# A change to a kernel

A Trainium2 kernel in Tile. Each change is traced through the code before it is run; then its result is given, and at the end why.

## The inputs

From the reference program:

~~~python
kernel_name = 'mk_pixart_seq_d1_seqx_r4_5fe24f'
~~~

The reference program's inputs, by name, type and shape:

~~~text
x: float32 [16, 256, 256]
cond_1024: float32 [16, 256]
ctx_1024: float32 [16, 256, 256]
L0_xcond_W_mod: float32 [256, 1536]
L0_xcond_b_mod: float32 [1536]
L0_xcond_W_qkv: float32 [256, 768]
L0_xcond_b_qkv: float32 [768]
L0_xcond_W_proj: float32 [256, 256]
L0_xcond_b_proj: float32 [256]
L0_xcond_W_qc: float32 [256, 256]
L0_xcond_b_qc: float32 [256]
L0_xcond_W_kvc: float32 [256, 512]
L0_xcond_b_kvc: float32 [512]
L0_xcond_W_cproj: float32 [256, 256]
L0_xcond_b_cproj: float32 [256]
L0_xcond_W_mlp1: float32 [256, 1024]
L0_xcond_b_mlp1: float32 [1024]
L0_xcond_W_mlp2: float32 [1024, 256]
L0_xcond_b_mlp2: float32 [256]
~~~

## The kernel

This version passes the check below.

~~~python
from collections import defaultdict
from itertools import islice, zip_longest
from contextlib import ExitStack
import concourse.bass as bass
import concourse.tile as tile
from concourse import mybir
from concourse.masks import make_identity
from concourse._compat import with_exitstack
F32 = mybir.dt.float32
F32R = mybir.dt.float32r
AF = mybir.ActivationFunctionType
ALU = mybir.AluOpType
AX = mybir.AxisListType
P = 128
EPS = 1e-6
@with_exitstack
def pixart_block(
    ctx: ExitStack,
    tc: tile.TileContext,
    x, cond, ctxt,
    W_mod, b_mod, W_qkv, W_proj, b_proj, W_qc, W_kvc,
    W_cproj, b_cproj, W_mlp1, W_mlp2, b_mlp2, bias_rows,
    out,
):
    nc = tc.nc
    B, N, H = x.shape
    NH = 16
    HD = H // NH
    SCALE = HD ** -0.5
    NT = N // P
    KC = H // P
    MLP = W_mlp1.shape[1]
    NF = MLP // P
    class InOrder:
        def __init__(self, eng, on):
            self.eng, self.on = eng, on
        def __getattr__(self, op):
            f = getattr(self.eng, op)
            def issue(*a, **k):
                i = f(*a, **k)
                return tc.keep_in_program_order(i) if self.on else i
            return issue
    E_ = {'M': ((-17, -12, -10, -1, 1), (0, 3, 4, 7, 9), (8, 11, 13, 15)), 'CUT': 8, 'LN': {'s': 'pool', 'c': 'pool', 'q': 'pool'}, 'ON': (1, 1, 1), 'L0': -16, 'L1': 1, 'S0': -7, 'A0': 0, 'T0': 1, 'H': (7, 11, 14, 15), 'S1': 5, 'A1': 7, 'L2': 9, 'T1': 9, 'S2': 32, 'AP': 23, 'DV': (0, 1), 'HP': (1, 0), 'BZ': {}, 'AV': {1: [(1, 2), (1, 3)], 9: [(0, 0), (0, 1)]}, 'AHEAD': (0, 0, 0, 0, 0, 2), 'W1P': [(-9, 1), (-8, 1), (-7, 1), (-6, 1), (-5, 1), (-5, 5), (-4, 1), (-4, 3), (-4, 5), (-3, 1), (-3, 3), (-3, 5), (-2, 1)], 'W2P': [(-4, 7), (-3, 0), (-3, 4), (-3, 6), (-3, 7), (-2, 2), (-2, 4), (-2, 6), (-1, 0), (-1, 1)], 'XP': 1, 'IL': 1, 'MF': 0, 'SH': 4, 'RAMP': 1, 'HA': 1, 'MP': 16, 'W': (7, 1, 0, 0), 'PRE': 'z0qp z0kp load rest ld2 one0 silu b12 brow L0a turn L0b b4 L0d scale T0t sc1 hik lok T0h T0l b4 shift b4 hiq L1a L1b bk loq K0a K0b K0x0 K0x1 K0y0p K0y1p L1d T1t K0l T1h K0l0 K0l1 Q0a Q0m bq Q0h Q0x0 Q0y0p Q0x1 Q0y1p T1l Q0l Q0l0 Q0l1 z1kp z1qp K1a K1b hiv lov Q1a Q1b K1x0 K1x1 K1y0 K1y1 K1l K1l0 K1l1 Q1x0 Q1x1 Q1y0 Q1y1 Q1l Q1l0 Q1l1 L2a L2b L2c V0a V0b bv b5 ld3', 'SL': {(-1, 0): 'V1a', (-1, 1): 'T2t T2h T2p vone z2kp z2qp', (-1, 2): 'V1b', (-1, 3): 'rest', (-1,4): 'M0 rest one1 ld4', (-1, 5): 'K2a L3a', (-1, 6): 'K2m L3b L3p L3c', (-1, 7): 'd3 one2 rest', (0, 0): 'd6 rest', (0, 1): 'rest', (0, 2): 'd3', (0, 4): 'rest', (1, 0): 'rest', (1, 2): 'rest', (1, 4): 'rest', (30, 0): 'd3', (30, 1): 'd2', (30, 2): 'd3', (30, 5): 'd3', (31, 1): 'd2'}}
    PE = InOrder(nc.tensor, True)
    ACT, DVE, POOL, SP = (InOrder(e, True) for e in (nc.scalar, nc.vector, nc.gpsimd, nc.sync))
    const = ctx.enter_context(tc.tile_pool(name="const", bufs=1))
    work = ctx.enter_context(tc.tile_pool(name="work", bufs=2))
    dram = ctx.enter_context(tc.tile_pool(name="dram", bufs=2, space=bass.MemoryType.DRAM))
    psum = ctx.enter_context(tc.tile_pool(name="psum", bufs=2, space=bass.MemoryType.PSUM))
    LONG, SHORT = "gen", "tr"
    ps_turn = [0]
    def ps_gen(name, tag=None):
        if tag is None and ps_turn[0] is not None:
            ps_turn[0] ^= 1
            tag = (SHORT, LONG)[ps_turn[0]]
        tag = tag or SHORT
        return psum.tile([P, 512], F32, tag=tag, name=name, bufs=2)
    wz = const.tile([P, P], F32, name="wz")
    DVE.memset(wz, 0.0)
    ident = const.tile([P, P], F32, name="ident")
    make_identity(nc, ident)
    mhalf = const.tile([P, 2], F32, name="mhalf")
    POOL.memset(mhalf, -0.5)
    big = [const.tile([P, 2, 8, N], F32R, name=f"big{i}") for i in range(3)]
    vts = [const.tile([P, NT, NH, 32], F32, name=f"v{i}") for i in range(3)]
    wself = const.tile([P, 16, H], F32R, name="wself")
    ones = const.tile([8, N], F32, name="ones")
    DVE.memset(ones, 1.0)
    BMOD, BQKV, BQC, BKVC, BM1 = 0, 12, 18, 20, 24
    ct_ = work.tile([B, 2, H], F32, tag="qkh", name="c_sb", bufs=3)
    c_sb, th = ct_[:, 0], ct_[:, 1]
    SP.dma_start(c_sb, cond)
    X = {}
    def tok(ap, b):
        return ap[b].rearrange("(t p) h -> p t h", p=P)
    def load_x(b):
        X[b] = work.tile([P, NT, H], F32, tag="x", name=f"x_{b}", bufs=5)
        SP.dma_start(X[b], tok(x, b))
    brow = const.tile([32, P], F32, name="brow")
    def stage(w_ap, c0, name, tag="pt", bufs=5, t=None, q=SP):
        if t is None:
            t = work.tile([P, KC, H], F32, tag=tag, name=name, bufs=bufs)
        q.dma_start(t, w_ap[:, c0:c0 + H].rearrange("(k p) c -> p k c", p=P))
        return t
    def split(hi, lo, src, eng=POOL, hp=0):
        (DVE, POOL, ACT)[E_['HP'][hp]].tensor_copy(hi, src) if E_['HP'][hp] < 2 else ACT.copy(hi, src)
        eng.tensor_tensor(lo, src, hi, ALU.subtract)
    def wtile(name, c):
        return [const.tile([P, KC, c], F32R, name=f"{name}{s}") for s in ("h", "l")]
    Wq, Wk, Wv, Wp = [[wself[:, 4 * i:4 * i + 2], wself[:, 4 * i + 2:4 * i + 4]] for i in range(4)]
    Wqc = wtile("wqc", H)
    Wkc, Wvc, Wcp = wtile("wkc", H), wtile("wvc", H), wtile("wcp", H)
    cpT = const.tile([P, 12, B], F32, name="cpT")
    bqkv = const.tile([P, 6, B], F32, name="bqkv")
    sc1 = const.tile([P, 2, 2, B], F32, name="sc1")
    bT = const.tile([P, 32], F32, name="bT")
    sT = const.tile([P, KC, B], F32, name="sT")
    cb = const.tile([P, H], F32, name="cb")
    gd = dram.tile([B, 4, H], F32, name="gd", bufs=1)
    cd = dram.tile([1, H], F32, name="cd", bufs=1)
    st = psum.tile([P, 2, 512], F32, tag="st", name="st", bufs=1)
    sp = psum.tile([P, 2, 512], F32, tag="s", name="s", bufs=1)
    spots = []
    def cols(dst, src, rhs, bias, name):
        pst = st[:, len(spots) % 2, 2 * B * len(spots):]
        spots.append(name)
        n = 0
        for w in src:
            for t in range(w.shape[2] // P):
                for k in range(KC):
                    PE.matmul(pst[:, n * B:(n + 1) * B], w[:, k, t * P:(t + 1) * P], rhs[:, k],
                              start=(k == 0), stop=(k == KC - 1))
                n += 1
        DVE.tensor_tensor(dst, pst[:, :n * B].rearrange("p (n b) -> p n b", b=B),
                          bias.unsqueeze(2).to_broadcast([P, n, B]), ALU.add)
    def cols_wide(dst, w, lhs, bias, name):
        row = work.tile([B, H], F32, tag="xg", name=f"row_{name}")
        pst = ps_gen(f"ps_{name}")
        for k in range(KC):
            PE.matmul(pst[:B, :H], lhs[:, k], w[:, k], start=(k == 0), stop=(k == KC - 1))
        ACT.copy(row, pst[:B, :H])
        yield
        pst = ps_gen(f"psc_{name}")
        for n in range(KC):
            PE.transpose(pst[:, n * B:(n + 1) * B], row[:, n * P:(n + 1) * P], ident[:B, :B])
        DVE.tensor_tensor(dst, pst[:, :KC * B].rearrange("p (n b) -> p n b", b=B),
                          bias.unsqueeze(2).to_broadcast([P, KC, B]), ALU.add)
    def busy(n, where):
        for _ in range(n):
            PE.matmul(where[:, :P], wz, wz, start=True, stop=True)
    ts = [work.tile([P, 2, KC, H], F32, tag="pt", name=f"wf{i}", bufs=5) for i in range(3)]
    wm0, wm1, wk, wq, wv = (ts[i // 2][:, i % 2] for i in range(5))
    dummy = const.tile([P, 2], F32, name="dummy")
    def f_load():
        X[0] = work.tile([P, NT, H], F32, tag="x", name="x_0", bufs=5)
        ACT.dma_start(X[0], tok(x, 0))
        stage(W_mod, H, "", t=wm1)
        SP.dma_start(brow, bias_rows)
        stage(W_qkv, H, "", t=wk)
        stage(W_mod, 0, "", t=wm0)
        stage(W_qkv, 0, "", t=wq)
        load_x(1)
        stage(W_qkv, 2 * H, "", t=wv)
    def f_silu():
        ACT.activation(dummy, mhalf, AF.Tanh)
        ACT.activation(th, c_sb, AF.Tanh, scale=0.5)
        DVE.scalar_tensor_tensor(th, th, 1.0, c_sb, ALU.add, ALU.mult)
    def f_turn():
        pst = st[:, 1, 480:]
        for k in range(KC):
            PE.transpose(pst[:, k * B:(k + 1) * B], th[:, k * P:(k + 1) * P], ident[:B, :B])
        ACT.mul(sT.rearrange("p k b -> p (k b)"), pst[:, :KC * B], 0.5)
    def f_brow():
        pst = sp[:, 1, :32]
        PE.transpose(pst[:, :32], brow, ident[:32, :32])
        ACT.copy(bT, pst[:, :32])
    def f_scale():
        cols(cpT[:, 2:4], [wm1], sT, bT[:, BMOD + 2:BMOD + 4], "scale")
    def f_sc1():
        DVE.tensor_scalar(sc1[:, 0], cpT[:, 2:4], 1.0, None, ALU.add)
    def f_shift():
        cols(cpT[:, 0:2], [wm0], sT, bT[:, BMOD:BMOD + 2], "shift")
    def f_b(i):
        w = (wq, wk, wv)[i]
        cols(bqkv[:, 2 * i:2 * i + 2], [w], cpT, bT[:, BQKV + 2 * i:BQKV + 2 * i + 2], "b" + "qkv"[i])
    def f_hi(i):
        ACT.copy((Wq, Wk, Wv)[i][0], (wq, wk, wv)[i])
    def f_lo(i):
        w = (Wq, Wk, Wv)[i]
        (POOL if i < 2 else DVE).tensor_tensor(w[1], (wq, wk, wv)[i], w[0], ALU.subtract)
    def setup_rest():
        gb = work.tile([B, 2, 2, H], F32, tag="pt", name="gb", bufs=5)
        gA, bb = gb[:, 0], gb[:, 1]
        bc = const.tile([1, H], F32, name="bc")
        wg, wp = stage(W_mod, 2 * H, "wga", "g", 3), stage(W_proj, 0, "wp_f", "g", 3)
        SP.dma_start(bb[:, 0], b_mod[2 * H:3 * H].partition_broadcast(B))
        SP.dma_start(bb[:, 1], b_proj.partition_broadcast(B))
        SP.dma_start(bc, b_cproj.partition_broadcast(1))
        wcp = stage(W_cproj, 0, "wcp_f", "x1", 5)
        yield
        pst = ps_gen("ps_ga")
        for k in range(KC):
            PE.matmul(pst[:B, :H], sT[:, k], wg[:, k], start=(k == 0), stop=(k == KC - 1))
        DVE.tensor_tensor(gA[:, 0], pst[:B, :H], bb[:, 0], ALU.add)
        yield
        pst = ps_gen("ps_pb")
        for k in range(KC):
            PE.matmul(pst[:B, :H], bqkv[:, 4 + k], wp[:, k], start=(k == 0), stop=(k == KC - 1))
        DVE.tensor_tensor(gA[:, 1], pst[:B, :H], bb[:, 1], ALU.add)
        DVE.tensor_tensor(gA[:, 1], gA[:, 1], gA[:, 0], ALU.mult)
        SP.dma_start(gd[:, 0:2], gA)
        yield
        pst = ps_gen("ps_cb")
        for k in range(KC):
            PE.matmul(pst[:1, :H], bT[:, BKVC + 2 + k:BKVC + 3 + k], wcp[:, k],
                      start=(k == 0), stop=(k == KC - 1))
        DVE.tensor_tensor(bc, pst[:1, :H], bc, ALU.add)
        SP.dma_start(cd, bc)
        yield
        wkc, wqc = stage(W_kvc, 0, "wkc_f", "g", 3), stage(W_qc, 0, "wqc_f", "c", 2)
        wvc = stage(W_kvc, H, "wvc_f", "x1", 5)
        yield
        split(Wp[0], Wp[1], wp)
        yield
        split(Wkc[0], Wkc[1], wkc)
        yield
        split(Wqc[0], Wqc[1], wqc)
        yield
        split(Wvc[0], Wvc[1], wvc)
        yield
        split(Wcp[0], Wcp[1], wcp)
    class Box:
        pass
    def layernorm(src, name):
        o = Box()
        def stats():
            o.st = work.tile([P, NT, 6], F32, tag="bnst", name=f"st_{name}")
            for t in range(NT):
                DVE.bn_stats(o.st[:, t], src()[:, t])
        def rstd(power=True):
            o.mv = work.tile([P, NT, 2], F32, tag="bnmv", name=f"mv_{name}")
            for t in range(NT):
                DVE.bn_aggr(o.mv[:, t], o.st[:, t])
            o.rs = work.tile([P, NT], F32, tag="rstd", name=f"rs_{name}")
            DVE.tensor_scalar(o.rs, o.mv[:, :, 1], EPS, None, ALU.add)
            if power:
                o.pow()
        def pow():
            POOL.tensor_tensor(o.rs, o.rs, mhalf, ALU.pow)
        def apply(eng=E_['LN'].get(name[0])):
            o.xn = work.tile([P, NT, H], F32, tag="xn", name=f"xn_{name}", bufs=3)
            if eng == "act":
                nb = work.tile([P, NT], F32, tag="nb", name=f"nb_{name}")
                DVE.scalar_tensor_tensor(nb, o.mv[:, :, 0], -1.0, o.rs, ALU.mult, ALU.mult)
            for t in range(NT):
                if eng == "act":
                    ACT.activation(o.xn[:, t], src()[:, t], AF.Identity, bias=nb[:, t:t + 1],
                                   scale=o.rs[:, t:t + 1])
                else:
                    (DVE if eng == "dve" else POOL).tensor_scalar(
                        o.xn[:, t], src()[:, t], o.mv[:, t, 0:1], o.rs[:, t:t + 1],
                        ALU.subtract, ALU.mult)
        o.steps, o.pow = [stats, rstd, apply], pow
        return o
    def transposed(src, name, scale=None, pool=False):
        o = Box()
        def turn():
            o.ps = ps_gen(f"psT_{name}", SHORT)
            for f in range(KC):
                for t in range(NT):
                    PE.transpose(o.ps[:, f * N + t * P:f * N + (t + 1) * P],
                                 src()[:, t, f * P:(f + 1) * P], ident)
        def high():
            hi = work.tile([P, KC, N], F32R, tag="xTh", name=f"xTh_{name}", bufs=5)
            lo = work.tile([P, KC, N], F32R, tag="xTl", name=f"xTl_{name}", bufs=5)
            o.xT = (hi, lo)
            if scale is None:
                ACT.copy(hi.rearrange("p k n -> p (k n)"), o.ps)
            else:
                for f in range(KC):
                    ACT.activation(hi[:, f], o.ps[:, f * N:(f + 1) * N], AF.Identity, scale=scale[f])
        def low():
            hi, lo = o.xT
            if scale is None:
                DVE.tensor_tensor(lo.rearrange("p k n -> p (k n)"), o.ps,
                                  hi.rearrange("p k n -> p (k n)"), ALU.subtract)
            else:
                for f in range(KC):
                    DVE.scalar_tensor_tensor(lo[:, f], o.ps[:, f * N:(f + 1) * N], scale[f],
                                             hi[:, f], ALU.mult, ALU.subtract)
        def low_pool():
            hi, lo = o.xT
            y = work.tile([P, KC, N], F32, tag="y", name=f"y_{name}", bufs=2)
            if scale is None:
                ACT.copy(y.rearrange("p k n -> p (k n)"), o.ps)
            else:
                for f in range(KC):
                    ACT.activation(y[:, f], o.ps[:, f * N:(f + 1) * N], AF.Identity, scale=scale[f])
            POOL.tensor_tensor(lo, y, hi, ALU.subtract)
        o.parts = [turn, high, low]
        o.low_pool = low_pool
        o.turn, o.high, o.low = turn, high, low_pool if pool else low
        return o
    def mm3(dst, W, f, xT):
        n = 0
        for k in range(KC):
            for a, b in ((W[0], xT[0]), (W[0], xT[1]), (W[1], xT[0])):
                PE.matmul(dst, a[:, k, f * P:(f + 1) * P], b[:, k],
                          start=(n == 0), stop=(n == 3 * KC - 1))
                n += 1
    def mm3_tok(dst, xT, t, W, kn=KC, start=True, stop=True):
        n = 0
        for k in range(kn):
            for a, b in ((xT[0], W[0]), (xT[0], W[1]), (xT[1], W[0])):
                PE.matmul(dst, a[:, k, t * P:(t + 1) * P], b[:, k],
                          start=(start and n == 0), stop=(stop and n == 3 * kn - 1))
                n += 1
    def lane(o, half):
        rows = slice(half * 64, half * 64 + 64)
        for low in (False, True):
            for f in range(2):
                for k in range(KC):
                    for a, b in (((1, 0),) if low else ((0, 0), (0, 1))):
                        xT, W = o.src.xT, o.W
                        x_, w_ = xT[a][rows, k], W[b][rows, k]
                        if o.tok:
                            x_ = x_[:, f * P:(f + 1) * P]
                        else:
                            w_ = w_[:, f * P:(f + 1) * P]
                        PE.matmul(o.ps[:, f * N:(f + 1) * N], *((x_, w_) if o.tok else (w_, x_)),
                                  start=o.fresh, stop=(half == 1 and low and k == KC - 1),
                                  skip_group_check=True)
                        o.fresh = False
                        yield
    def lanes(x, y):
        if x:
            x.ps, x.fresh = ps_gen(f"ps_{x.name}", LONG), True
        return zip_longest(*(lane(o, half) for half, o in enumerate((x, y)) if o))
    def run(steps, n=12):
        for _ in islice(steps, n):
            pass
    def to_stack(W, src, bias, dst, which, name):
        o = Box()
        lo_row = (2, 1)[which]
        o.W, o.src, o.tok, o.name = W, src, False, name
        def first():
            o.ps = ps_gen(f"ps_{name}", LONG)
            mm3(o.ps[:, 0:N], W, 0, src.xT)
        def third():
            mm3(o.ps[:, N:], W, 1, src.xT)
        def second():
            third()
            high()
        def high():
            o.hi = work.tile([P, KC, N], F32R, tag="qkh", name=f"h_{name}", bufs=3)
            for f in range(KC):
                ACT.activation(o.hi[:, f], o.ps[:, f * N:(f + 1) * N], AF.Identity, bias=bias[f])
        def low():
            o.lo = work.tile([P, KC, N], F32R, tag="qkl", name=f"l_{name}", bufs=3)
            for f in range(KC):
                DVE.scalar_tensor_tensor(o.lo[:, f], o.ps[:, f * N:(f + 1) * N], bias[f], o.hi[:, f],
                                         ALU.add, ALU.subtract)
        def low_pool():
            o.lo = work.tile([P, KC, N], F32R, tag="qkl", name=f"l_{name}", bufs=3)
            y = work.tile([P, KC, N], F32, tag="A", name=f"y_{name}", bufs=1)
            for f in range(KC):
                ACT.activation(y[:, f], o.ps[:, f * N:(f + 1) * N], AF.Identity, bias=bias[f])
            POOL.tensor_tensor(o.lo, y, o.hi, ALU.subtract)
        def send(f, part, q=SP):
            row = f * 64 + ((0, 3 - lo_row)[part] if part < 2 else lo_row)
            q.dma_start(dst[row:row + 4 * HD - 3:4].bitcast(F32), (o.hi if part < 2 else o.lo)[:, f].bitcast(F32))
        def send_all():
            for part in range(3):
                for f in range(KC):
                    send(f, part)
        o.send = send
        o.parts = [first, second, low]
        o.third = third
        o.low_pool = low_pool
        o.high, o.low = high, low
        o.send_high = lambda: [send(f, part) for part in range(2) for f in range(KC)]
        o.send_low = lambda: [send(f, 2) for f in range(KC)]
        o.steps = [first, second, lambda: (low(), send_all())]
        return o
    def to_v(W, src, vt, name):
        o = Box()
        o.W, o.src, o.tok, o.name = W, src, True, f"v_{name}"
        def first():
            o.ps = ps_gen(f"psv_{name}", SHORT)
            mm3_tok(o.ps[:, 0:H], src.xT, 0, W)
        def second():
            mm3_tok(o.ps[:, H:], src.xT, 1, W)
            keep()
        def keep():
            ACT.copy(vt[:, :, :, 0:HD], o.ps.rearrange("p (t h i) -> p t h i", t=NT, h=NH))
        o.steps = [first, second]
        o.keep = keep
        return o
    X1 = {}
    G = {}
    X2d = dram.tile([B, N, H], F32, name="x2d", bufs=1)
    def load(u):
        if u.kind == "s":
            load_x(u.b)
        else:
            u.ct = work.tile([P, NT, H], F32, tag="c", name=f"c_{u.b}")
            SP.dma_start(u.ct, tok(ctxt, u.b))
    def bc_t(ap):
        return ap.unsqueeze(1).to_broadcast([P, NT, H])
    def build_pre(u):
        b = u.b
        u.mx = None
        if u.kind == "s":
            ln = layernorm(lambda: X[b], f"s{b}")
            u.ln = [ln]
            T = transposed(lambda: ln.xn, f"s{b}", [sc1[:, 0, f, b:b + 1] for f in range(KC)])
            u.T = [T]
            u.K = to_stack(Wk, T, [bqkv[:, 2 + f, b:b + 1] for f in range(KC)], u.k, 1, f"k{b}")
            u.Q = to_stack(Wq, T, [bqkv[:, f, b:b + 1] for f in range(KC)], u.q, 0, f"q{b}")
            u.V = to_v(Wv, T, u.v, f"s{b}")
        else:
            lc = layernorm(lambda: u.ct, f"c{b}")
            lx = layernorm(lambda: X1[b], f"q{b}")
            u.ln = [lc, lx]
            Tc = transposed(lambda: lc.xn, f"c{b}", pool=True)
            Tx = transposed(lambda: lx.xn, f"q{b}", pool=True)
            u.T = [Tc, Tx]
            u.K = to_stack(Wkc, Tc, [bT[:, BKVC + f:BKVC + f + 1] for f in range(KC)], u.k, 1, f"kc{b}")
            u.Q = to_stack(Wqc, Tx, [bT[:, BQC + f:BQC + f + 1] for f in range(KC)], u.q, 0, f"qc{b}")
            u.V = to_v(Wvc, Tc, u.v, f"c{b}")
    def build_post(u):
        b, name = u.b, f"{u.kind}{u.b}"
        W = Wp if u.kind == "s" else Wcp
        o = Box()
        def begin():
            if u.kind == "c":
                return
            G[b] = work.tile([P, 2, H], F32, tag="g", name=f"g_{b}", bufs=3)
            SP.dma_start(G[b].rearrange("p a h -> p (a h)"),
                         gd[b, 0:2].rearrange("a h -> (a h)").partition_broadcast(P))
        def gate():
            if u.kind == "c":
                return
            o.xg = work.tile([P, NT, H], F32, tag="xg", name=f"xg_{b}")
            POOL.tensor_tensor(o.xg, X[b], bc_t(G[b][:, 1]), ALU.add)
        def turn(hf):
            o.ps = ps_gen(f"psA{hf}_{name}", SHORT)
            for t in range(NT):
                for r in range(2):
                    PE.transpose(o.ps[:, (2 * t + r) * P:(2 * t + r + 1) * P],
                                 u.oT[hf][:, r, t * P:(t + 1) * P], ident)
        def norm(hf):
            if hf == 0:
                o.A = work.tile([P, NT, H], F32, tag="A", name=f"A_{name}", bufs=1)
            pv = o.ps.rearrange("p (x h c) -> p x h c", x=4, h=4)
            rc = work.tile([P, 4, 4, 1], F32, tag="rc", name=f"rc{hf}_{name}")
            DVE.reciprocal(rc, pv[:, :, :, HD:HD + 1])
            A = o.A.rearrange("p t (r f) -> p (t r) f", r=2)[:, :, 64 * hf:64 * hf + 64]
            DVE.tensor_tensor(A.rearrange("p x (h i) -> p x h i", h=4),
                              pv[:, :, :, 0:HD], rc.to_broadcast([P, 4, 4, HD]), ALU.mult)
        aT = transposed(lambda: o.A, f"a{name}", pool=True)
        def proj(half):
            if half == 0:
                o.ps = ps_gen(f"psP_{name}")
            for t in range(NT):
                for k in range(KC):
                    for a, b in (((1, 0),) if half else ((0, 0), (0, 1))):
                        PE.matmul(o.ps[:, t * H:(t + 1) * H], aT.xT[a][:, k, t * P:(t + 1) * P], W[b][:, k],
                                  start=(half == t == k == b == 0), stop=(half == 1 and t == NT - 1 and k == KC - 1),
                                  skip_group_check=True)
        def end():
            t1 = work.tile([P, NT, H], F32, tag="t1", name=f"t1_{name}")
            o.t1 = t1
            ACT.copy(t1.rearrange("p t h -> p (t h)"), o.ps)
        def add():
            t1 = o.t1
            if u.kind == "s":
                POOL.tensor_tensor(t1, t1, bc_t(G[b][:, 0]), ALU.mult)
                X1[b] = work.tile([P, NT, H], F32, tag="x1", name=f"x1_{b}", bufs=5)
                POOL.tensor_tensor(X1[b], o.xg, t1, ALU.add)
            else:
                POOL.tensor_tensor(t1, t1, X1[b], ALU.add)
                o.out = t1
        def store():
            if u.kind == "c":
                SP.dma_start(tok(X2d, b), o.out)
        o.W, o.src, o.tok, o.name = W, aT, True, f"P_{name}"
        o.aT, o.begin, o.gate, o.turn, o.norm, o.proj, o.end, o.add, o.store = aT, begin, gate, turn, norm, proj, end, add, store
        u.post = o
        o.hurry = u.kind == "s" and b in (0, B - 1)
    def heads(g):
        return [(par, 2 * g + j) for j in range(2) for par in range(2)]
    turn_of_s = [0]
    def s_tile(u, g, par, t, bank=None, home=sp):
        alone = bank is None
        if alone:
            turn_of_s[0] ^= 1
            bank = turn_of_s[0]
        apart = isinstance(home, tuple)
        for j in range(2):
            PE.matmul((home[bank] if apart else home[:, bank])[:, j * N:(j + 1) * N],
                      u.q[par * 64:par * 64 + 63, 2 * g + j, t * P:(t + 1) * P],
                      u.k[par * 64:par * 64 + 63, 2 * g + j, :], start=True, stop=True)
            if j == 0:
                yield
        if u.mx is None:
            u.mx = work.tile([P, 2, 2, 4, NT], F32, tag="mx", name=f"mx_{u.n}", bufs=3)
        mx = u.mx.rearrange("p f r a t -> p r f a t")
        a = slice(2 * (g % 2), 2 * (g % 2) + 2)
        if alone or apart:
            src = home[bank] if apart else sp[:, bank]
            DVE.tensor_reduce(mx[:, par, g // 2, a, t], src.rearrange("p (j n) -> p j n", j=2),
                              AX.X, ALU.max)
        elif bank == 1:
            DVE.tensor_reduce(mx[:, :, g // 2, a, t], home.rearrange("p r (j n) -> p r j n", j=2),
                              AX.X, ALU.max)
        yield
    def m_part(u, hf):
        pst = ps_gen(f"psm_{u.n}_{hf}", SHORT)
        PE.transpose(pst[:16, :P], u.mx[:, hf].rearrange("p r a t -> p (r a t)"), ident)
        m = work.tile([16, P], F32R, tag="m", name=f"m_{u.n}_{hf}", bufs=1)
        ACT.mul(m, pst[:16, :P], -1.0)
        for par in range(2):
            SP.dma_start(u.q[par * 64 + 63:par * 64 + 64, 4 * hf:4 * hf + 4, :].bitcast(F32),
                         m[par * 8:(par + 1) * 8].bitcast(F32))
    def t_part(u, pair, par, st):
        for c in range(NT):
            PE.matmul(st[:, par, c * N:(c + 1) * N],
                      u.k[par * 64:par * 64 + 64, pair, c * P:(c + 1) * P],
                      u.q[par * 64:par * 64 + 64, pair, :], start=True, stop=True)
            if c == 0:
                yield
        yield
    def exp(u, pair, st):
        u.pt[pair] = work.tile([P, 2, NT, N], F32, tag="pt", name=f"pt_{u.n}_{pair}", bufs=5)
        ACT.activation(u.pt[pair].rearrange("p r c n -> p (r c n)"), st.rearrange("p r n -> p (r n)"),
                       AF.Exp, scale=SCALE)
    later = []
    def exps():
        for f in later:
            f()
        later.clear()
    def in_turn(*pieces):
        for _ in range(2):
            for f in pieces:
                next(f)
    def av_part(u, g):
        if g % 2 == 0:
            u.po = ps_gen(f"o_{u.n}_{g}", SHORT).rearrange("p (g n) -> p g n", g=2)
        for c in range(NT):
            for h in range(4):
                par, pair = g % 2, g // 2 * 4 + h
                PE.matmul(u.po[h * 32:(h + 1) * 32, g % 2], u.v[:, c, par * 8 + pair], u.pt[pair][:, par, c],
                          start=(c == 0), stop=(c == NT - 1), tile_position=(0, h * 32))
        if g % 2 == 1:
            oT = work.tile([P, 2, N], F32, tag="oT", name=f"oT_{u.n}_{g}")
            last = u.n == nu - 1 and g == 3
            (DVE.tensor_copy if last else ACT.copy)(oT.rearrange("p g n -> p (g n)"),
                                                    u.po.rearrange("p g n -> p (g n)"))
            u.oT.append(oT)
    seq = [("s", b) for b in range(4)]
    for b in range(B):
        if b + 4 < B:
            seq.append(("s", b + 4))
        seq.append(("c", b))
    units = []
    for n, (kind, b) in enumerate(seq):
        u = Box()
        u.n, u.kind, u.b = n, kind, b
        u.qk, u.v = big[n % 3], vts[n % 3]
        u.q, u.k = u.qk[:, 0], u.qk[:, 1]
        u.oT, u.pt = [], {}
        units.append(u)
    nu = len(units)
    M = {}
    def mlp_load(b):
        m = M[b] = Box()
        m.h, m.hT = {}, {}
        m.xt = work.tile([P, NT, H], F32, tag="x", name=f"x2_{b}", bufs=5)
        SP.dma_start(m.xt, tok(X2d, b))
        m.ln = layernorm(lambda: m.xt, f"m{b}")
    def mlp_bias(b):
        POOL.tensor_tensor(M[b].xt, M[b].xt, bc_t(cb), ALU.add)
    def mlp_stats(b):
        M[b].ln.steps[0]()
        M[b].ln.steps[1]()
    def mlp_apply(b):
        M[b].ln.steps[2]("dve")
    def mlp_residual(b):
        m = M[b]
        m.g = work.tile([P, 2, H], F32, tag="g", name=f"gm_{b}", bufs=3)
        SP.dma_start(m.g.rearrange("p a h -> p (a h)"),
                     gd[b, 2:4].rearrange("a h -> (a h)").partition_broadcast(P))
        m.xg = work.tile([P, NT, H], F32, tag="xg", name=f"xmg_{b}")
        DVE.tensor_tensor(m.xg, m.xt, bc_t(m.g[:, 1]), ALU.add)
    def mlp_T(b):
        m = M[b]
        pst = ps_gen(f"psT_m{b}", SHORT)
        for f in range(KC):
            for t in range(NT):
                PE.transpose(pst[:, f * N + t * P:f * N + (t + 1) * P],
                             m.ln.xn[:, t, f * P:(f + 1) * P], ident)
        y = work.tile([P, KC, N], F32, tag="y", name=f"xTf_m{b}", bufs=2)
        hi, lo = (Wkc, Wqc)[b % 2]
        for f in range(KC):
            DVE.tensor_scalar(y[:, f], pst[:, f * N:(f + 1) * N], sc1[:, 1, f, b:b + 1],
                              cpT[:, 6 + f, b:b + 1], ALU.mult, ALU.add)
        if b in E_['DV']:
            DVE.tensor_copy(hi, y)
        else:
            for f in range(KC):
                ACT.activation(hi[:, f], pst[:, f * N:(f + 1) * N], AF.Identity,
                               bias=cpT[:, 6 + f, b:b + 1], scale=sc1[:, 1, f, b:b + 1])
        DVE.tensor_tensor(lo, y, hi, ALU.subtract)
        m.xT = (hi, lo)
    NCH = NF // 2
    def mlp_first(b, c, park=None):
        ph = ps_gen(f"ph_{b}_{c}", LONG).rearrange("p (j n) -> p j n", j=2)
        for j in range(2):
            mm3(ph[:, j], W1, 2 * c + j, M[b].xT)
        if park is not None:
            kept = work.tile([P, 2, N], F32, tag=park[0], name=f"hk_{b}_{c}", bufs=park[1])
            for j in range(2):
                f = BM1 + 2 * c + j
                DVE.tensor_scalar(kept[:, j], ph[:, j], bT[:, f:f + 1], None, ALU.add)
            ph = kept
        M[b].h[c] = ph
    def mlp_gelu(b, c):
        ph = M[b].h.pop(c)
        hf = work.tile([P, 2, N], F32, tag="pt", name=f"hf_{b}_{c}", bufs=5)
        hh = work.tile([P, 2, N], F32R, tag="qkh", name=f"hh_{b}_{c}", bufs=3)
        hl = work.tile([P, 2, N], F32R, tag="qkl", name=f"hl_{b}_{c}", bufs=3)
        for dst in (hf, hh):
            if b == 0:
                ACT.activation(dst, ph, AF.Gelu_apprx_tanh)
                continue
            for j in range(2):
                f = BM1 + 2 * c + j
                ACT.activation(dst[:, j], ph[:, j], AF.Gelu_apprx_tanh, bias=bT[:, f:f + 1])
        POOL.tensor_tensor(hl, hf, hh, ALU.subtract)
        M[b].hT[c] = (hh, hl)
    def mlp_second(b, c):
        m = M[b]
        hT = m.hT.pop(c)
        if c == 0:
            m.po = [(sp, st)[b % 2][:, t, :H] for t in range(NT)]
        for t in range(NT):
            mm3_tok(m.po[t], hT, t, [W2[0][:, 2 * c:2 * c + 2], W2[1][:, 2 * c:2 * c + 2]],
                    kn=2, start=(c == 0), stop=(c == NCH - 1))
        if c == NCH - 1:
            t1 = work.tile([P, NT, H], F32, tag="t1", name=f"mt_{b}")
            for t in range(NT):
                DVE.tensor_tensor(t1[:, t], m.po[t], m.g[:, 0], ALU.mult)
            y = work.tile([P, NT, H], F32, tag="x1", name=f"y_{b}", bufs=5)
            DVE.tensor_tensor(y, m.xg, t1, ALU.add)
            SP.dma_start(tok(out, b), y)
    W1P, W2P = E_['W1P'], E_['W2P']
    W1 = [wself[:, 8 * i:8 * i + 8].rearrange("p (k c) h -> p k (c h)", k=KC) for i in range(2)]
    W2 = [big[2][:, 0], big[2][:, 1]]
    def mlp_w1():
        wf = []
        SP.dma_start(cb, cd[0].partition_broadcast(P))
        for j in range(4):
            wf.append(stage(W_mlp1, j * H, f"w1_{j}", "x"))
            yield
        wm = []
        for c in (3, 4):
            wm.append(stage(W_mod, c * H, f"wmod{c}", "g", 3))
            yield
        parts = (cols_wide(cpT[:, 6 + k:8 + k], wm[k // 2], sT, bT[:, BMOD + 6 + k:BMOD + 8 + k], f"cpm{k}")
                 for k in (0, 2))
        mod = (x for p in parts for x in (p, p))
        def cut(j):
            c = slice(j * H, (j + 1) * H)
            split(W1[0][:, :, c], W1[1][:, :, c], wf[j], hp=1)
        m = next(mod)
        next(m)
        yield
        cut(0)
        yield
        cut(1)
        yield
        next(m, None)
        next(mod)
        m = next(mod)
        next(m)
        yield
        cut(2)
        yield
        cut(3)
        yield
        next(m, None)
        DVE.tensor_scalar(sc1[:, 1], cpT[:, 8:10], 1.0, None, ALU.add)
    def mlp_w2():
        wf = []
        for j in range(4):
            wf.append(work.tile([P, 2, H], F32, tag="x", name=f"w2_{j}", bufs=5))
            SP.dma_start(wf[j], W_mlp2[j * H:(j + 1) * H].rearrange("(k p) c -> p k c", p=P))
            yield
        wgm = stage(W_mod, 5 * H, "wgm", "g", 3)
        gB, bb = [work.tile([B, 2, H], F32, tag="c", name=n) for n in ("gB", "bb2")]
        SP.dma_start(bb[:, 0], b_mod[5 * H:6 * H].partition_broadcast(B))
        SP.dma_start(bb[:, 1], b_mlp2.partition_broadcast(B))
        for j, t in enumerate(wf):
            yield
            split(W2[0][:, 2 * j:2 * j + 2], W2[1][:, 2 * j:2 * j + 2], t, hp=1)
        yield
        pst = ps_gen("ps_gm")
        for k in range(KC):
            PE.matmul(pst[:B, :H], sT[:, k], wgm[:, k], start=(k == 0), stop=(k == KC - 1))
        DVE.tensor_tensor(gB[:, 0], pst[:B, :H], bb[:, 0], ALU.add)
        DVE.tensor_tensor(gB[:, 1], bb[:, 1], gB[:, 0], ALU.mult)
        SP.dma_start(gd[:, 2:4], gB)
    for u in units:
        build_pre(u)
        build_post(u)
    at = defaultdict(list)
    w1, w2, rest = mlp_w1(), mlp_w2(), setup_rest()
    u0, u1 = units[:2]
    def one_rows(i):
        for par in range(2):
            SP.dma_start(big[i][par * 64 + 63:par * 64 + 64, 1].bitcast(F32), ones)
    u2 = units[2]
    word = {}
    for n, v in (("0", u0), ("1", u1), ("2", u2)):
        for c in "KQV":
            o = getattr(v, c)
            for k, f in zip("abc", o.steps):
                word[c + n + k] = f
        for k, f in zip("abc", v.ln[0].steps):
            word["L" + n + k] = f
        word["L" + n + "d"] = lambda v=v: v.ln[0].steps[2]("dve")
        word["L" + n + "e"] = lambda v=v: v.ln[0].steps[2]("act")
        word["T" + n + "a"] = lambda v=v: (v.T[0].turn(), v.T[0].high())
        word["T" + n + "b"] = v.T[0].low
    for n, v in (("0", u0), ("1", u1), ("2", u2)):
        word["T" + n + "t"], word["T" + n + "h"], word["T" + n + "l"] = v.T[0].parts
        word["T" + n + "p"] = v.T[0].low_pool
        for c in "KQ":
            o = getattr(v, c)
            word[c + n + "l"] = o.parts[2]
            word[c + n + "m"], word[c + n + "h"] = o.third, o.high
            word[c + n + "p"] = o.low_pool
            for f in range(KC):
                for q, k in enumerate("xyl"):
                    word[f"{c}{n}{k}{f}"] = lambda o=o, q=q, f=f: o.send(f, q)
                    word[f"{c}{n}{k}{f}p"] = lambda o=o, q=q, f=f: o.send(f, q, POOL)
            word[c + n + "s"] = lambda o=o: [o.send(f, q) for f in range(KC) for q in range(3)]
    for n in range(2):
        for i in range(16):
            word[f"s{n}.{i}"] = lambda n=n, i=i: in_turn(s_tile(units[n], i // 4, i // 2 % 2, i % 2))
        for h in range(2):
            word[f"m{n}.{h}"] = lambda n=n, h=h: m_part(units[n], h)
    for n in range(3):
        word[f"one{n}"] = lambda n=n: one_rows(n)
    for n in range(3):
        for h, c in enumerate("qk"):
            for e, q in (("", DVE), ("p", POOL)):
                word[f"z{n}{c}{e}"] = lambda n=n, h=h, q=q: q.memset(big[n][:, h].bitcast(F32), 0.0)
    for n in range(40):
        word[f"b{n}"] = lambda n=n: busy(n, sp[:, 0])
        word[f"d{n}"] = lambda n=n: busy(n, ps_gen("ps_warm", SHORT))
        word[f"c{n}"] = lambda n=n: busy(n, st[:, 1])
    for n in (2, 3, 4):
        word[f"ld{n}"] = lambda n=n: load(units[n])
    u3 = units[3]
    for k, f in zip("abpc", (u3.ln[0].steps[0], lambda: u3.ln[0].steps[1](False), u3.ln[0].pow, u3.ln[0].steps[2])):
        word["L3" + k] = f
    word["M0"] = lambda: m_part(u0, 0)
    word["rest"] = lambda: next(rest, None)
    word["vone"] = lambda: [POOL.memset(v[:, :, :, HD:], 1.0) for v in vts]
    for n, f in (("load", f_load), ("silu", f_silu), ("turn", f_turn), ("brow", f_brow),
                 ("scale", f_scale), ("sc1", f_sc1), ("shift", f_shift)):
        word[n] = f
    for i in range(3):
        for n, f in (("b", f_b), ("hi", f_hi), ("lo", f_lo)):
            word[n + "qkv"[i]] = lambda f=f, i=i: f(i)
    for w in E_['PRE'].split():
        word[w]()
    for p, ws in E_['SL'].items():
        at[p] += [word[w] for w in ws.split()]
    ACT.on, POOL.on, SP.on = E_['ON']
    at_end = defaultdict(list)
    def end(p, f, *a):
        at_end[p // 16 - 1, p % 16].append(lambda: f(*a))
    for b, ps in enumerate(E_['M']):
        for p, f in zip(ps, (mlp_load, mlp_bias, mlp_stats, mlp_apply, mlp_T)):
            end(p, f, b)
    for c, p in enumerate(E_['H']):
        end(p, mlp_first, 0, c, (("c", 2), ("x1", 5))[c // 2])
    def unit(n):
        return units[n] if 0 <= n < nu else None
    def visit(n, k, home=sp):
        v, e = unit(n + 1), k
        s = []
        if v:
            s = [s_tile(v, e // 2, par, e % 2, par, home) for par in range(2)]
        if n < 0:
            in_turn(*s)
            return
        bank = sp if n == nu - 1 and k % 2 else st
        t = [t_part(units[n], k, par, bank) for par in range(2)]
        in_turn(*s)
        in_turn(*t)
        later.append(lambda: exp(units[n], k, bank))
    def beat(n, k):
        if n < 0:
            visit(n, k, (st, sp)[k % 2])
            return
        cur, prev, nxt = unit(n), unit(n - 1), unit(n + 1)
        q2, q3, q4 = (v if v and v.n >= m else None
                      for v, m in zip(map(unit, (n + 2, n + 3, n + 4)), (1, 2, 3)))
        p1, p2, p3 = (v and v.post for v in map(unit, (n - 1, n - 2, n - 3)))
        whole = n > nu - 4
        if n - 2 > nu - 5:
            p2 = None
        if n - 3 > nu - 5 or p3 and p3.hurry:
            p3 = None
        q3T = q3
        lc = q4 if q4 and q4.kind == "c" else None
        ls = q4 if q4 and q4.kind == "s" else None
        lx = q3 if q3 and q3.kind == "c" else None
        late = lx and lx.b in (0, 1, B - 2, B - 1)
        early = lc if lc and lc.b not in (0, 1, B - 2, B - 1) else None
        if k == 0 and q2:
            q2.K.high()
            q2.K.send_high()
        if k == 2 and p2:
            p2.end()
        if k == 4 and q2:
            q2.Q.high()
            q2.Q.send_high()
        if k == 6 and q2:
            q2.V.keep()
        light = k == 6 and nxt and 3 < n < nu - 4 and not lx
        home = sp
        if light:
            home = sp[:, 0], ps_gen("s1", SHORT)
        elif nxt and n * 8 + k >= nu * 8 - 17 and k % 2:
            home = ps_gen("s0", LONG), ps_gen("s1", LONG)
        visit(n, k, home)
        if k == 0:
            if cur:
                m_part(cur, 1)
            exps()
            if prev:
                av_part(prev, 2)
                av_part(prev, 3)
            if q2:
                q2.K.low()
                q2.K.send_low()
            if p3:
                p3.add()
            if ls and n > 0:
                load(ls)
            if lc:
                lc.ln[0].steps[0]()
            if p1:
                p1.gate()
        elif k == 1:
            exps()
            run(lanes(q2 and q2.Q, p2))
            if lc:
                lc.ln[0].steps[1]()
                lc.ln[0].steps[2]()
        elif k == 2:
            exps()
            if prev:
                p1.turn(1)
            if q3T:
                q3T.T[0].turn()
                q3T.T[0].high()
            if prev:
                p1.norm(1)
            if p2 and p2.hurry:
                p2.add()
        elif k == 3:
            exps()
            if q3T and q3T.kind == "s":
                q3T.T[0].low()
            run(lanes(q2 and q2.V, q2 and q2.Q))
            if q3T and q3T.kind == "c":
                q3T.T[0].low()
        elif k == 4:
            if nxt:
                m_part(nxt, 0)
            exps()
            if cur:
                av_part(cur, 0)
                av_part(cur, 1)
            if prev:
                p1.aT.turn()
                p1.aT.high()
            if q2:
                q2.Q.low()
                q2.Q.send_low()
            if p3:
                p3.store()
            if late:
                for f in lx.ln[1].steps:
                    f()
            if ls and not late:
                ls.ln[0].steps[0]()
                ls.ln[0].steps[1](False)
        elif k == 5:
            exps()
            run(lanes(q3 and q3.K, q2 and q2.V))
            if prev:
                p1.aT.low()
            if ls and late:
                for f in ls.ln[0].steps:
                    f()
            elif ls:
                ls.ln[0].pow()
                ls.ln[0].steps[2]()
            if early:
                early.ln[1].steps[0]()
            v = unit(n + 5)
            if v and v.kind == "c":
                load(v)
        elif k == 6:
            exps()
            if cur:
                cur.post.begin()
                cur.post.turn(0)
            if lx:
                lx.T[1].turn()
                lx.T[1].high()
            if early:
                early.ln[1].steps[1]()
                early.ln[1].steps[2]()
            if prev and whole:
                p1.proj(0)
                p1.proj(1)
        elif k == 7:
            exps()
            run(lanes(None if whole else p1, q3 and q3.K))
            if prev and whole:
                p1.end()
                p1.add()
                p1.store()
            if cur:
                cur.post.norm(0)
            if lx:
                lx.T[1].low()
    ps_turn[0] = None
    for n in range(-1, nu):
        ACT.on = E_['ON'][0] or n >= nu - 1
        for k in range(8):
            beat(n, k)
            for f in at[n, k]:
                f()
            if (n - nu, k) in W1P:
                next(w1, None)
            if (n - nu, k) in W2P:
                next(w2, None)
            for q in (2 * k, 2 * k + 1):
                for f in at_end[n - nu, q]:
                    f()
    last = units[-1]
    av_part(last, 2)
    av_part(last, 3)
    o = last.post
    pst = iter([lambda: o.turn(1), lambda: o.norm(1),
                lambda: (o.aT.turn(), o.aT.high()), o.aT.low,
                lambda: o.proj(0), lambda: o.proj(1), lambda: (o.end(), o.add(), o.store())])
    chunks = [(b, c) for b in range(B) for c in range(NCH)]
    mlp_first(*chunks[4])
    mlp_gelu(*chunks[0])
    next(pst)()
    mlp_first(*chunks[5])
    next(pst)()
    for i, (b, c) in enumerate(chunks):
        ACT.on = i < E_['AP']
        if i + 1 < len(chunks):
            mlp_gelu(*chunks[i + 1])
        if c == 0 and 0 < b < B - 1:
            mlp_T(b + 1)
        if i > 3 and i + 2 < len(chunks):
            mlp_first(*chunks[i + 2])
        if i > 0:
            mlp_second(*chunks[i - 1])
        for _, f in zip(range(1), pst):
            f()
        if c == 1 and 2 < b + 2 < B:
            mlp_bias(b + 2)
            mlp_stats(b + 2)
            mlp_apply(b + 2)
        if c == 2:
            mlp_residual(b)
        if c == 3 and b + 3 < B:
            mlp_load(b + 3)
    mlp_second(*chunks[-1])
_P = 'L0_xcond_'
_INS = ['x', 'cond_1024', 'ctx_1024'] + [_P + n for n in (
    'W_mod', 'b_mod', 'W_qkv', 'W_proj', 'b_proj', 'W_qc', 'W_kvc',
    'W_cproj', 'b_cproj', 'W_mlp1', 'W_mlp2', 'b_mlp2')] + ['bias_rows']
_OUTS = [((16, 256, 256), 'float32')]
def _layout(inputs):
    import numpy as _np
    def heads_inner(a):
        s = a.shape
        return a.reshape(s[:-1] + (s[-1] // 128, 8, 16)).swapaxes(-1, -2).reshape(s)
    a = {n: _np.asarray(v) for n, v in inputs.items()}
    for n, c in (("qkv", 512), ("qc", 256), ("kvc", 256)):
        for k in ("W_", "b_"):
            k = _P + k + n
            a[k] = _np.concatenate([heads_inner(a[k][..., :c]), a[k][..., c:]], axis=-1)
    a["bias_rows"] = _np.concatenate(
        [a[_P + n].reshape(-1, 128) for n in ("b_mod", "b_qkv", "b_qc", "b_kvc", "b_mlp1")])
    return {n: _np.ascontiguousarray(v) for n, v in ((n, a[n]) for n in _INS)}
def kernel(**inputs):
    import numpy as _np
    import concourse.bacc as _bacc
    import concourse.tile as _tile
    from concourse import mybir as _mybir
    from concourse.bass_utils import run_bass_kernel_spmd as _run
    nc = _bacc.Bacc("TRN2", target_bir_lowering=False, num_devices=1)
    arrays, args = {}, []
    for name, a in _layout(inputs).items():
        arrays[f"in_{name}_dram"] = a
        args.append(nc.dram_tensor(f"in_{name}_dram", a.shape, _mybir.dt.from_np(a.dtype), kind="ExternalInput").ap())
    for i, (shape, dtype) in enumerate(_OUTS):
        dt = _mybir.dt.from_np(_np.dtype(dtype))
        args.append(nc.dram_tensor(f"out_{i}_dram", shape, dt, kind="ExternalOutput").ap())
    with _tile.TileContext(nc, schedule_with_timeline_sim=True) as tc:
        pixart_block(tc, *args)
    r = _run(nc, [arrays], core_ids=[0])
    return r.results[0]["out_0_dram"]
~~~

## The check

Each version is built for the chip and then run in the instruction-level simulator with its race detector on. The run must end, and the outputs must be finite and agree with the reference within bounds. A version can fail by a data race, a semaphore race, a deadlock, NaN or inf, wrong values, a read of memory that it has not written, or a refusal by the build. The simulator fills memory that was never written with NaN and refuses most reads of bytes that still belong to an earlier tile. Tile gives a tile its slot at its first write; tiles of one tag take their slots in the order in which the code first writes them, while other ready work may be reordered; a deadlock over slots is found when the kernel is built.

## Change 1, to the kernel above

~~~diff
--- before.py
+++ after.py
@@ -40,7 +40,7 @@
                 i = f(*a, **k)
                 return tc.keep_in_program_order(i) if self.on else i
             return issue
-    E_ = {'M': ((-17, -12, -10, -1, 1), (0, 3, 4, 7, 9), (8, 11, 13, 15)), 'CUT': 8, 'LN': {'s': 'pool', 'c': 'pool', 'q': 'pool'}, 'ON': (1, 1, 1), 'L0': -16, 'L1': 1, 'S0': -7, 'A0': 0, 'T0': 1, 'H': (7, 11, 14, 15), 'S1': 5, 'A1': 7, 'L2': 9, 'T1': 9, 'S2': 32, 'AP': 23, 'DV': (0, 1), 'HP': (1, 0), 'BZ': {}, 'AV': {1: [(1, 2), (1, 3)], 9: [(0, 0), (0, 1)]}, 'AHEAD': (0, 0, 0, 0, 0, 2), 'W1P': [(-9, 1), (-8, 1), (-7, 1), (-6, 1), (-5, 1), (-5, 5), (-4, 1), (-4, 3), (-4, 5), (-3, 1), (-3, 3), (-3, 5), (-2, 1)], 'W2P': [(-4, 7), (-3, 0), (-3, 4), (-3, 6), (-3, 7), (-2, 2), (-2, 4), (-2, 6), (-1, 0), (-1, 1)], 'XP': 1, 'IL': 1, 'MF': 0, 'SH': 4, 'RAMP': 1, 'HA': 1, 'MP': 16, 'W': (7, 1, 0, 0), 'PRE': 'z0qp z0kp load rest ld2 one0 silu b12 brow L0a turn L0b b4 L0d scale T0t sc1 hik lok T0h T0l b4 shift b4 hiq L1a L1b bk loq K0a K0b K0x0 K0x1 K0y0p K0y1p L1d T1t K0l T1h K0l0 K0l1 Q0a Q0m bq Q0h Q0x0 Q0y0p Q0x1 Q0y1p T1l Q0l Q0l0 Q0l1 z1kp z1qp K1a K1b hiv lov Q1a Q1b K1x0 K1x1 K1y0 K1y1 K1l K1l0 K1l1 Q1x0 Q1x1 Q1y0 Q1y1 Q1l Q1l0 Q1l1 L2a L2b L2c V0a V0b bv b5 ld3', 'SL': {(-1, 0): 'V1a', (-1, 1): 'T2t T2h T2p vone z2kp z2qp', (-1, 2): 'V1b', (-1, 3): 'rest', (-1,4): 'M0 rest one1 ld4', (-1, 5): 'K2a L3a', (-1, 6): 'K2m L3b L3p L3c', (-1, 7): 'd3 one2 rest', (0, 0): 'd6 rest', (0, 1): 'rest', (0, 2): 'd3', (0, 4): 'rest', (1, 0): 'rest', (1, 2): 'rest', (1, 4): 'rest', (30, 0): 'd3', (30, 1): 'd2', (30, 2): 'd3', (30, 5): 'd3', (31, 1): 'd2'}}
+    E_ = {'HT': 'tr', 'M': ((-30, -28, -25, -20, -15), (-16, -13, -9, -5, 1), (8, 11, 13, 15)), 'CUT': 8, 'LN': {'s': 'pool', 'c': 'pool', 'q': 'pool'}, 'ON': (1, 1, 1), 'L0': -16, 'L1': 1, 'S0': -7, 'A0': 0, 'T0': 1, 'H': ((-9, 0, 0, 'x1', 5), (-5, 0, 1, 'xg', 2), (-1, 0, 2, 'x1', 5), (3, 0, 3, 'c', 2), (7, 1, 0, 'c', 2), (11, 1, 1, 'xg', 2), (14, 1, 2), (15, 1, 3)), 'S1': 5, 'A1': 7, 'L2': 9, 'T1': 9, 'S2': 32, 'AP': 23, 'DV': (0, 1), 'HP': (1, 0), 'BZ': {}, 'AV': {1: [(1, 2), (1, 3)], 9: [(0, 0), (0, 1)]}, 'AHEAD': (0, 0, 0, 0, 0, 2), 'W1P': [(-9, 1), (-8, 1), (-7, 1), (-6, 1), (-5, 1), (-5, 5), (-4, 1), (-4, 3), (-4, 5), (-3, 1), (-3, 3), (-3, 5), (-3, 7)], 'W2P': [(-4, 7), (-3, 0), (-3, 4), (-3, 6), (-3, 7), (-2, 2), (-2, 4), (-2, 6), (-1, 0), (-1, 1)], 'XP': 1, 'IL': 1, 'MF': 0, 'SH': 4, 'RAMP': 1, 'HA': 1, 'MP': 16, 'W': (7, 1, 0, 0), 'PRE': 'z0qp z0kp load rest ld2 one0 silu b12 brow L0a turn L0b b4 L0d scale T0t sc1 hik lok T0h T0l b4 shift b4 hiq L1a L1b bk loq K0a K0b K0x0 K0x1 K0y0p K0y1p L1d T1t K0l T1h K0l0 K0l1 Q0a Q0m bq Q0h Q0x0 Q0y0p Q0x1 Q0y1p T1l Q0l Q0l0 Q0l1 z1kp z1qp K1a K1b hiv lov Q1a Q1b K1x0 K1x1 K1y0 K1y1 K1l K1l0 K1l1 Q1x0 Q1x1 Q1y0 Q1y1 Q1l Q1l0 Q1l1 L2a L2b L2c V0a V0b bv b5 ld3', 'SL': {(-1, 0): 'V1a', (-1, 1): 'T2t T2h T2p vone z2kp z2qp', (-1, 2): 'V1b', (-1, 3): 'rest', (-1,4): 'M0 rest one1 ld4', (-1, 5): 'K2a L3a', (-1, 6): 'K2m L3b L3p L3c', (-1, 7): 'd3 one2 rest', (0, 0): 'd6 rest', (0, 1): 'rest', (0, 2): 'd3', (0, 4): 'rest', (1, 0): 'rest', (1, 2): 'rest', (1, 4): 'rest', (30, 0): 'd3', (30, 1): 'd2', (30, 2): 'd3'}}
     PE = InOrder(nc.tensor, True)
     ACT, DVE, POOL, SP = (InOrder(e, True) for e in (nc.scalar, nc.vector, nc.gpsimd, nc.sync))
     const = ctx.enter_context(tc.tile_pool(name="const", bufs=1))
@@ -594,8 +594,8 @@
         DVE.tensor_tensor(lo, y, hi, ALU.subtract)
         m.xT = (hi, lo)
     NCH = NF // 2
-    def mlp_first(b, c, park=None):
-        ph = ps_gen(f"ph_{b}_{c}", LONG).rearrange("p (j n) -> p j n", j=2)
+    def mlp_first(b, c, park=None, tag=LONG):
+        ph = ps_gen(f"ph_{b}_{c}", tag).rearrange("p (j n) -> p j n", j=2)
         for j in range(2):
             mm3(ph[:, j], W1, 2 * c + j, M[b].xT)
         if park is not None:
@@ -611,7 +611,7 @@
         hh = work.tile([P, 2, N], F32R, tag="qkh", name=f"hh_{b}_{c}", bufs=3)
         hl = work.tile([P, 2, N], F32R, tag="qkl", name=f"hl_{b}_{c}", bufs=3)
         for dst in (hf, hh):
-            if b == 0:
+            if b == 0 or b == 1 and c < 2:
                 ACT.activation(dst, ph, AF.Gelu_apprx_tanh)
                 continue
             for j in range(2):
@@ -766,8 +766,8 @@
     for b, ps in enumerate(E_['M']):
         for p, f in zip(ps, (mlp_load, mlp_bias, mlp_stats, mlp_apply, mlp_T)):
             end(p, f, b)
-    for c, p in enumerate(E_['H']):
-        end(p, mlp_first, 0, c, (("c", 2), ("x1", 5))[c // 2])
+    for p, b, c, *park in E_['H']:
+        end(p, mlp_first, b, c, park or None, E_['HT'] if p < 0 else LONG)
     def unit(n):
         return units[n] if 0 <= n < nu else None
     def visit(n, k, home=sp):
@@ -945,10 +945,8 @@
                 lambda: (o.aT.turn(), o.aT.high()), o.aT.low,
                 lambda: o.proj(0), lambda: o.proj(1), lambda: (o.end(), o.add(), o.store())])
     chunks = [(b, c) for b in range(B) for c in range(NCH)]
-    mlp_first(*chunks[4])
     mlp_gelu(*chunks[0])
     next(pst)()
-    mlp_first(*chunks[5])
     next(pst)()
     for i, (b, c) in enumerate(chunks):
         ACT.on = i < E_['AP']
@@ -956,7 +954,7 @@
             mlp_gelu(*chunks[i + 1])
         if c == 0 and 0 < b < B - 1:
             mlp_T(b + 1)
-        if i > 3 and i + 2 < len(chunks):
+        if i > 5 and i + 2 < len(chunks):
             mlp_first(*chunks[i + 2])
         if i > 0:
             mlp_second(*chunks[i - 1])
~~~

### Trace

**Step 1. The diff, by hunk.**
- `E_`: adds `'HT': 'tr'`. It moves the `'M'` times for batches 0 and 1 earlier, and makes `'H'` a list of (time, batch, chunk, park tag, bufs). The last `W1P` entry moves from (-2, 1) to (-3, 7), and the filler `(30, 5)` goes. `W2P` is untouched. Pool tags touched by the moves: `x`, `xn`, `bnst`, `bnmv`, `rstd`, `y`, `x1`, `xg`, `c`, and PSUM `tr`/`gen`.
- `mlp_first`: the PSUM tag becomes an argument.
- `mlp_gelu`: chunks (1,0) and (1,1) are treated as already biased.
- The `E_['H']` loop passes batch, park and tag.
- The tail drops `mlp_first(*chunks[4])` and `[5]`, and the guard `i > 3` becomes `i > 5`.

**Step 2. Decoding the times.** `end` files p under `(p // 16 - 1, p % 16)`, and beat k runs q = 2k and 2k+1. B = 16 gives nu = 32.
- M[0]: -30 → (-3, 2), beat (29,1); -28 → (29,2); -25 → (29,3); -20 → (-3,12), beat (29,6); -15 → (-2,1), beat (30,0).
- M[1]: -16 → (-2,0), beat (30,0); -13 → (-2,3), beat (30,1); -9 → (-2,7), beat (30,3); -5 → (30,5); 1 → (31,0).
- H: -9 is beat (30,3), -5 is (30,5), -1 is (30,7), 3 is (31,1), 7 is (31,3), 11 is (31,5), and 14 and 15 are (31,7).

**Step 3. Are modulation columns ready for the earlier `mlp_T(0)`?** `mlp_w1` needs 13 `next` calls: four W1 loads, two `wmod` loads, the first row, cuts 0 and 1, the second row, cuts 2 and 3, then the finish. `W1P` still has 13 entries. The finish, `DVE.tensor_scalar(sc1[:, 1], cpT[:, 8:10], ...)`, now falls at beat (29,7), before `mlp_T(0)` at (30,0). The bias row `cb` was loaded by the first call at beat (23,1). Both are written before they are read.

**Step 4. Does `mlp_T` overwrite live weights?** `hi, lo = (Wkc, Wqc)[b % 2]`. Unit 31's K runs at n = 28 (`lanes(q3 and q3.K, ...)` at k = 5 and `lanes(None if whole else p1, q3 and q3.K)` at k = 7), before beat (30,0). Unit 31's Q ends at (29,3), and `mlp_T(1)` writes Wqc at (31,0). These weights are dead by then. W1's last cut is at (29,5), ahead of the first `mlp_first` at (30,3).

**Step 5. Slots of tag `x`, five of them.** Users in the order written near the end: X[15] (`load(ls)` at n = 22), w1_0..w1_3 (n = 23 to 26), w2_0 at (28,7), w2_1 at (29,0), x2_0 at (29,1), w2_2 at (29,4), w2_3 at (29,6), x2_1 at (30,0).
- X[15] is last read by `gate` at (27,0). Cuts 0 and 1 at (28,3) and (28,5) release w1_0 and w1_1. So w2_0, w2_1 and x2_0 take three released slots, with w1_2 and w1_3 in the other two.
- Cut 2 at (29,3) frees a slot for w2_2; cut 3 at (29,5) frees one for w2_3.
- After (29,6) the holders are w2_0, w2_1, w2_2, w2_3 and x2_0: five of five.

**Step 6. Which of the five goes before x2_1?** x2_0 is read again by `mlp_residual(0)` (`DVE.tensor_tensor(m.xg, m.xt, ...)`) in the tail at c = 2, so it stays. For the w2 tiles, run `mlp_w2`: calls 1 to 4 load; call 5 at (29,7) stages `wgm` and `bb` and stops at the `yield` that precedes the first split. Call 6 at (30,2) runs split 0; call 7 at (30,4) split 1; call 8 at (30,6) split 2; call 9 at (31,0) split 3. So x2_1's first write, the `SP.dma_start(m.xt, tok(X2d, b))` of `mlp_load(1)` at (30,0), must await split 0, issued later at (30,2).

**Step 7. Can split 0 run while that load waits?** `split(..., hp=1)` takes `E_['HP'][1] = 0`, so `hi` is a DVE copy, and `eng.tensor_tensor(lo, src, hi, ALU.subtract)` runs on the default `POOL`. w2_0 is released only after the POOL subtract.
Between the two in code order, at (30,1), stands `mlp_bias(1)`: `POOL.tensor_tensor(M[b].xt, M[b].xt, bc_t(cb), ALU.add)`. It reads x2_1 and so needs the blocked load.
May POOL pass over it? `ACT.on, POOL.on, SP.on = E_['ON']` with (1, 1, 1), and `issue` returns `tc.keep_in_program_order(i)`. POOL is held to code order.
The cycle: the load of x2_1 waits for w2_0's slot; that slot waits for split 0's POOL subtract; the subtract stands behind `mlp_bias(1)` on POOL; `mlp_bias(1)` waits for the load. Splits 1 to 3 are further back on POOL, so no other holder can break it.

**Step 8. Cross-check against the old times.** With M[1] at 0, x2_1 came at (31,0), and `next(w2)` runs before the `at_end` list within a beat. Splits 0 to 3 were already issued, so slots came free without x2_1. The count explains why the former order was free of the cycle.

**Step 9. Parked chunks.** `xg` has two slots. Chunks (0,1) and (1,1) take them at (30,5) and (31,5), and `xmg_0` at i = 2 gets the slot that `mlp_gelu(0,1)` released at i = 0. Tag `c`: gB and bb2 are last used by call 10 at (31,1), and beat (31,1) parks (0,3) after it. The gelu of (0,3) comes at i = 2. These waits lie backward in code order.

**Step 10. Bias and the tail.** Parked chunks (0,0) to (1,1) get bias in the DVE `tensor_scalar`, matching `b == 0 or b == 1 and c < 2`. Chunks (1,2) and (1,3) stay in the two `gen` banks. Chunk 8 is first computed at i = 6, after gelu of chunk 6 at i = 5. Chunks 4 to 7 are all produced by `'H'`, so the removed calls leave no gap. The parked write is DVE from PSUM to SBUF in F32, which the Trainium skill's PSUM page allows.

**Step 11. Weighing.** Arithmetic, weight lifetimes and parking hold. The slot cycle on tag `x` does not depend on timing: five live tiles, a sixth requested, and the only releases behind a POOL instruction that needs the sixth. It should be met when the schedule is built, before any value exists. The forecast is a deadlock over slots.

Verdict before the run: it deadlocks (chance of passing: 4 in 100).

### Result

The version deadlocked.

~~~text
DeadlockException: Deadlock detected!
Tile x2_1_10603 (needed by I-10604, InstDMACopy from kernel.py::40) is waiting for a slot of tag 'x' of pool 'work' (bufs=5); all of that tag's slots are held by w2_0_10238, w2_1_10289, w2_2_10463, w2_3_10523, x2_0_10336.
If the tiles on a line above must be live at the same time, raise bufs= for their tag or give some of them another tag.
  line 1004, in kernel: with _tile.TileContext(nc, schedule_with_timeline_sim=True) as tc:
~~~

## Trying a fix

Steps 6 and 7 already found this fault. The message has x2_1_10603 waiting on tag 'x' (bufs=5), held by w2_0_10238, w2_1_10289, w2_2_10463, w2_3_10523 and x2_0_10336. A repair must issue split 0 before beat (30,0); moving the loop's yield does so and keeps the new M[1] times.

~~~diff
--- before.py
+++ after.py
@@ -683,6 +683,6 @@
         SP.dma_start(bb[:, 1], b_mlp2.partition_broadcast(B))
         for j, t in enumerate(wf):
+            split(W2[0][:, 2 * j:2 * j + 2], W2[1][:, 2 * j:2 * j + 2], t, hp=1)
             yield
-            split(W2[0][:, 2 * j:2 * j + 2], W2[1][:, 2 * j:2 * j + 2], t, hp=1)
         yield
         pst = ps_gen("ps_gm")
~~~

Call 5 at (29,7) now runs split 0, so w2_0 is released before x2_1 asks. Splits 1 to 3 fall at (30,2), (30,4) and (30,6), and call 10 still writes the gates at (31,1). The risk is big[2]: unit 29 reads it last in the t_part of (29,7), issued before the split, so any wait for its reads lies backward. Parking slots also appear to be released in code order; a hidden second fault remains possible. Chance of passing: 87 in 100.

The patched version passed the check.

The run confirms that issuing split 0 at (29,7) cures the fault; the patched version was not run on a chip. The try's "A repair must issue split 0 before beat (30,0)" is too strong: entries -16 and -13 of `'M'` are another place, by moving the load and bias behind split 0. In exchange, the DVE and POOL work written between (29,7) and split 0's old place at (30,2) now stands behind split 0.

## Why change 1 failed

Where no other slot of the tag can come free, an in-order engine may not meet a reader of a new tile before the instruction that frees that tile's slot. This comes from `bufs=5` on tag `x` and from `keep_in_program_order`, which `'ON': (1, 1, 1)` applies to POOL.

In the first kernel the `'M'` entry 0 put `mlp_load(1)` at (31,0). There `next(w2, None)` runs split 3 before the `at_end` list, so all four splits stood ahead of the load and of `mlp_bias(1)`.

On a chip. The build stops while the instructions are being ordered, so no program exists and nothing reaches a chip.

The trace in hindsight. Step 7 decided it, on the holders counted in steps 5 and 6. Step 1 leaves out that the filler `(31, 1): 'd2'` goes too, which does not touch tag `x`. The failing run settles that the cycle is met in the build. It does not test steps 4, 9 and 10 on weight lifetimes, parking and bias; the patched version keeps those lines and passed, which supports them there. The message does not show the order of the POOL pair; that link rests on the printed code, and the pass with split 0 moved ahead of the bias agrees with it.

To carry over. When a load into a full tag is moved earlier, count the live holders at its new place. Then check that at least one release can finish without the new tile: neither it nor anything it waits for may stand behind a consumer of that tile on an engine held to program order.
